# A change to a kernel

A Trainium2 kernel in Tile for eight cores. Each change is traced through the code before it is run; then its result is given, and at the end why.

## The inputs

From the reference program:

~~~python
kernel_name = 'mk_vit_tower_postln_d1_tok_img768_r4_ef3a3f'
~~~

The reference program's inputs, by name, type and shape, before any split over the cores:

~~~text
x: bfloat16 [32, 3, 64, 64]
L0_tok_W: bfloat16 [192, 768]
L0_tok_b: bfloat16 [192]
L0_attn_in_proj_w: bfloat16 [4, 768, 192]
L0_attn_conv_w: bfloat16 [4, 384, 4]
L0_attn_conv_b: bfloat16 [4, 384]
L0_attn_x_proj_w: bfloat16 [4, 44, 384]
L0_attn_dt_proj_w: bfloat16 [4, 384, 12]
L0_attn_dt_proj_b: bfloat16 [4, 384]
L0_attn_A_log: bfloat16 [4, 384, 16]
L0_attn_D_param: bfloat16 [4, 384]
L0_attn_out_proj_w: bfloat16 [4, 192, 384]
L0_attn_ln_g: bfloat16 [4, 192]
L0_attn_ln_b: bfloat16 [4, 192]
L0_ffn_Wr: bfloat16 [8, 192]
L0_ffn_Wi: bfloat16 [8, 768, 192]
L0_ffn_bi: bfloat16 [8, 768]
L0_ffn_Wo: bfloat16 [8, 192, 768]
L0_ffn_bo: bfloat16 [8, 192]
~~~

## The kernel

This version passes the check below. Parts that the changes do not touch are left out, as marked.

~~~python
import struct
import concourse.bass as bass
import concourse.tile as tile
from concourse import mybir
BF = mybir.dt.bfloat16
F32 = mybir.dt.float32
ACT = mybir.ActivationFunctionType
ALU = mybir.AluOpType
PSUM = bass.MemoryType.PSUM
L = 4
DM = 192
DI = 384
NST = 16
R = 12
NTOK = 64
NH = 2
TT = NTOK // NH
NS = TT // 16
GROUPS = [list(range(8))]
def input_shard_spec():
    ax = ("core_a", "core_b", "hbm")
    return {
        "x": (ax, None, None, None),
        "L0_ffn_Wi": (ax, None, None),
        "L0_ffn_bi": (ax, None),
        "L0_ffn_Wo": (ax, None, None),
    }
def kernel(tc, ins, outs):
    nc = tc.nc
    V, S, G, T = nc.vector, nc.scalar, nc.gpsimd, nc.tensor
# ... lines 31 to 34 left out
    with ExitStack() as ctx:
        const = ctx.enter_context(tc.tile_pool(name="const", bufs=1))
        xr = const.tile([12, 4096], BF, name="xr")
        tokw = const.tile([96, 2, 768], BF, name="tokw")
        inw = const.tile([128, 6, DM], BF, name="inw")
        convw = const.tile([128, L, 3, 4], BF, name="convw")
        xpw = const.tile([44, L, DI], BF, name="xpw")
        dtw = const.tile([128, L, 3, R], BF, name="dtw")
        dtb = const.tile([128, L, 3], BF, name="dtb")
        cb = const.tile([128, L, 3], BF, name="cb")
        alog = const.tile([128, L, 3, NST], BF, name="alog")
        dpar = const.tile([128, L, 3], BF, name="dpar")
        lng = const.tile([96, L, 2], BF, name="lng")
        lnb = const.tile([96, L, 2], BF, name="lnb")
        rows = const.tile([1, DM], BF, name="rows")
        my_in = const.tile([128, 3, DM], BF, name="my_in")
        my_out = const.tile([96, 2, DI], BF, name="my_out")
        my_outh = const.tile([96, DI], BF, name="my_outh")
        wi = const.tile([128, 6, DM], BF, name="wi")
        wo = const.tile([96, 2, 768], BF, name="wo")
        wr = const.tile([8, DM], BF, name="wr")
        bo = const.tile([8, DM], BF, name="bo")
        wiT = const.tile([128, 2, 768], BF, name="wiT")
        def ld(out, in_, q=nc.sync):
            q.dma_start(out=out, in_=in_)
# ... lines 60 to 84 left out
        EN = mybir.EngineType
        ctx.enter_context(tc.manual_schedule(engines={EN.PE, EN.Activation, EN.DVE, EN.Pool}))
        S.preload_act_table_set("natural_log_exp_and_others")
        hsend = [const.tile([97, 2, TT], BF, name=f"hsend{h}") for h in range(NH)]
        hall = [const.tile([128, 8, 2, TT], BF, name=f"hall{h}") for h in range(NH)]
        identf = const.tile([128, 128], F32, name="identf")
        ident = const.tile([128, 128], BF, name="ident")
        G.memset(identf[:], 0.0)
        G.affine_select(out=identf[:], in_=identf[:], compare_op=ALU.not_equal, fill=1.0, base=0,
                        pattern=[[-1, 128]], channel_multiplier=1)
        V.tensor_copy(ident[:], identf[:])
        ones = const.tile([1, NTOK], BF, name="ones")
        V.memset(ones[:], 1.0)
        nmean = const.tile([96, 96], BF, name="nmean")
        V.memset(nmean[:], -1.0 / DM)
        ones97 = const.tile([97, 96], BF, name="ones97")
        V.memset(ones97[:], 1.0)
        onesf = const.tile([96, 96], F32, name="onesf")
        V.memset(onesf[:], 1.0)
        eps = const.tile([128, 1], F32, name="eps")
# ... lines 105 to 107 left out
        xpad, dA, dblS, sqt = [], [], [], []
        for h in range(NH):
            xp_ = const.tile([128, 3, NS, 19], BF, name=f"xpad{h}")
            V.memset(xp_[:], 0.0)
            xpad.append(xp_)
            da_ = const.tile([128, 3, NST, NS, 16], F32, name=f"dA{h}")
            G.memset(da_[:, :, :, :, 0], 0.0)
            dA.append(da_)
            dblS.append(const.tile([32, TT], BF, name=f"dblS{h}"))
            sq_ = const.tile([97, 2, TT], BF, name=f"sqt{h}")
# ... lines 118 to 123 left out
        tokT = const.tile([128, 6, DM], BF, name="tokT")
        pT = const.tile([128, 2, 4, 3, 16], BF, name="pT")
        inwT = const.tile([96, 2, 768], BF, name="inwT")
        xpwT = const.tile([128, L, 3, 32], BF, name="xpwT")
        dtwT = const.tile([44, L, 3, 128], BF, name="dtwT")
        wcT = const.tile([128, L, 3, DI], BF, name="wcT")
        cdbT = const.tile([3, L, 2, 128], BF, name="cdbT")
        diag = const.tile([128, L, 3, 128, 5], BF, name="diag")
        identE = const.tile([128, 128, 5], BF, name="identE")
        cw5 = const.tile([128, L, 3, 5], BF, name="cw5")
        eA = const.tile([128, L, 3, NST], F32, name="eA")
        woT = const.tile([128, 6, DM], BF, name="woT")
        wrT = const.tile([96, 2, 8], F32, name="wrT")
        wshi = const.tile([96, 2 * DI], BF, name="wshi")
        walli = const.tile([96, 8, 2 * DI], BF, name="walli")
        wsho = const.tile([128, 3, 96], BF, name="wsho")
        wallo = const.tile([128, 8, 3, 96], BF, name="wallo")
        x0f = const.tile([96, 2, NTOK], F32, name="x0f")
        xT0 = const.tile([96, 2, NTOK], BF, name="xT0")
        hv = const.tile([96, 2, NTOK], F32, name="hv")
        hTf = const.tile([96, 2, NTOK], F32, name="hTf")
        work = ctx.enter_context(tc.tile_pool(name="work", bufs=2))
        big = ctx.enter_context(tc.tile_pool(name="big", bufs=1))
        with ExitStack() as mctx:
            psX = mctx.enter_context(tc.tile_pool(name="psX", bufs=1, space=PSUM))
            psB = mctx.enter_context(tc.tile_pool(name="psB", bufs=2, space=PSUM))
            pm_, py_, zo_ = [], [], []
            for h in range(NH):
                pm_.append(psX.tile([128, 512], F32, name=f"pm{h}"))
                py_.append(psX.tile([128, 512], F32, name=f"py{h}"))
                zo_.append(psX.tile([128, 512], F32, name=f"zo{h}"))
            tt = lambda e, o, a, b, op: e.tensor_tensor(out=o, in0=a, in1=b, op=op)
            sel = const.tile([32, NST], BF, name="sel")
            sel2 = const.tile([32, 2, 128], BF, name="sel2")
            selc = const.tile([32, 2], F32, name="selc")
            xr2 = const.tile([12, 4, 4, 256], BF, name="xr2")
            pp = psB.tile([128, 2, 16, 12], BF, name="B", tag="B")
            for hy in range(4):
                (S.copy if hy == 1 else V.tensor_copy)(xr2[:, hy].rearrange("p w (y x) -> p w y x", y=16), xr[:, hy * 1024:(hy + 1) * 1024].rearrange("p (y w x) -> p w y x", y=16, w=4))
            for hy in (0, 2, 1, 3):
                for wx in range(4):
                    for yh in range(2):
                        T.transpose(pp[:, yh, hy * 4 + wx, :], xr2[:, hy, wx, yh * 128:(yh + 1) * 128], ident[0:12, 0:12])
            V.tensor_copy(pT[:].rearrange("p h b c t -> p h t (b c)"), pp[:])
            V.tensor_copy(identE[:], ident[:].unsqueeze(2).to_broadcast([128, 128, 5]))
            for k in range(6):
                cc, yh = k // 2, k % 2
                if k % 3 == 0:
                    tw = (py_[1] if k else zo_[1])[:, 0:288].bitcast(BF).rearrange("p (k d) -> p k d", k=3)
                for e in range(2):
                    src = tokw[:, e, :].rearrange("p (y x c) -> p c y x", y=16, x=16)[:, cc, yh * 8:(yh + 1) * 8, :]
                    T.transpose(tw[:, k % 3, e * 96:(e + 1) * 96], src, ident[0:96, 0:96])
                if k == 2:
                    S.copy(tokT[:, 0:3, :], tw)
                if k == 5:
                    V.tensor_copy(tokT[:, 3:6, :], tw)
            blkI = const.tile([3, 3, TT], BF, name="blkI")
            V.tensor_copy(blkI[:], ident[0:3, 0:3].unsqueeze(2).to_broadcast([3, 3, TT]))
            def prep_sel():
                V.tensor_tensor(out=sel[:], in0=ident[0:32, 0:16], in1=ident[0:32, 16:32], op=ALU.add)
                V.reduce_sum(selc[:, 0:1], identf[0:32, 0:16], axis=mybir.AxisListType.X)
                V.reduce_sum(selc[:, 1:2], identf[0:32, 16:32], axis=mybir.AxisListType.X)
                V.tensor_copy(sel2[:], selc[:].unsqueeze(2).to_broadcast([32, 2, 128]))
            def embed():
                t = psB.tile([96, 2, NTOK], F32, name="B", tag="B")
                for c in range(2):
                    for k in range(6):
                        T.matmul(t[:, c, :], lhsT=tokT[:, k, c * 96:(c + 1) * 96], rhs=pT[:, k % 2, :, k // 2, :], start=k == 0, stop=False)
                    T.matmul(t[:, c, :], lhsT=rows[:, c * 96:(c + 1) * 96], rhs=ones[:], start=False, stop=True)
                S.copy(xT0[:], t[:])
                return t
            def prep_in0(s):
                bank = (py_[0], pm_[1])[s]
                t = bank[0:96, 0:384].bitcast(BF).rearrange("p (c e) -> p c e", c=2)
                for c in range(2):
                    for e in range(3):
                        T.transpose(t[:, c, e * 128:(e + 1) * 128], inw[:, s * 3 + e, c * 96:(c + 1) * 96], ident[:])
                return lambda: V.tensor_copy(inwT[:, :, s * DI:(s + 1) * DI], t)
            def prep_cw():
                G.tensor_copy(cw5[:, :, :, 0:4], convw[:])
                G.tensor_copy(cw5[:, :, :, 4], dpar[:])
            def prep_bi():
                G.memset(wiT[96:128], 0.0)
                ld(wiT[96:97, 0, :].rearrange("o (f p) -> o f p", f=6), ins["L0_ffn_bi"].rearrange("o (p f) -> o f p", p=128))
            def prep_diag(l, c, e):
                tt(e, diag[:, l, c], identE[:], cw5[:, l, c, :].unsqueeze(1).to_broadcast([128, 128, 5]), ALU.mult)
            def prep_cdb(l):
                t = (psB.tile([128, 512], F32, name="B", tag="B") if l else zo_[0])[0:3, 0:128].bitcast(BF).rearrange("p (j d) -> p j d", j=2)
                T.transpose(t[:, 0, :], cb[:, l, :], ident[:])
                T.transpose(t[:, 1, :], dtb[:, l, :], ident[:])
                return lambda: S.copy(cdbT[:, l], t)
            def prep_xp():
                t = psB.tile([128, L * 3, 32], BF, name="B", tag="B")
                for l in range(L):
                    for c in range(3):
                        T.transpose(t[:, l * 3 + c, :], xpw[0:32, l, :].rearrange("e (p c) -> e c p", c=3)[:, c, :], ident[0:32, 0:32])
                return lambda: V.tensor_copy(xpwT[:].rearrange("p l c e -> p (l c) e"), t[:])
            def prep_dt(l0, l1):
                t = py_[l0 // 2][:, 0:384].bitcast(BF).rearrange("p (l c d) -> p l c d", l=2, c=3) if l0 else psB.tile([64, 2, 3, 128], BF, name="B", tag="B")
                for l in range(l0, l1):
                    for c in range(3):
                        T.transpose(t[32:44, l - l0, c, :], dtw[:, l, c, :], ident[:])
                return lambda: V.tensor_copy(dtwT[32:44, l0:l1], t[32:44, 0:l1 - l0])
            def prep_wc(l, c, e):
                t = psB.tile([128, DI], F32, name="B", tag="B") if l else (py_[0], py_[1], zo_[1])[c][:, 0:DI]
                T.matmul(t[:], lhsT=xpw[32:44, l, :].rearrange("e (p c) -> e c p", c=3)[:, c, :], rhs=dtwT[32:44, l].rearrange("r e d -> r (e d)"), start=True, stop=True)
                if l == 0:
                    return t
                return lambda: S.copy(wcT[:, l, c, :], t[:])
            def prep_A():
                G.tensor_scalar(out=eA[:], in0=alog[:], scalar1=80.0, scalar2=None, op0=ALU.min)
            def prep_out(bank):
                ta = bank[:, 0:3 * 96].rearrange("p (c d) -> p c d", c=3)
                for c in range(3):
                    for o in range(2):
                        T.matmul(ta[:, c, :], lhsT=my_out[:, o, :].rearrange("e (p c) -> e c p", c=3)[:, c, :], rhs=nmean[:], start=c + o == 0, stop=False, skip_group_check=True)
                    T.matmul(ta[:, c, :], lhsT=my_outh[:].rearrange("e (p c) -> e c p", c=3)[:, c, :], rhs=ident[0:96, 0:96], start=False, stop=True, skip_group_check=True)
                return lambda: S.copy(wsho[:], ta)
            def prep_in_shard():
                t = zo_[1][0:96, 0:DI].bitcast(BF).rearrange("p (c e) -> p c e", c=2)
                for c in range(2):
                    for e in range(3):
                        T.transpose(t[:, c, e * 128:(e + 1) * 128], my_in[:, e, c * 96:(c + 1) * 96], ident[:])
                return lambda: S.copy(wshi[:].rearrange("p (c e) -> p c e", c=2), t)
            cx = ExitStack()
            ccs = {}
            def open_cc():
                ccs["cc"] = cx.enter_context(tc.collective(replica_groups=GROUPS, shared_outs=[walli[:], wallo[:]], sems=2))
            def send_in():
                cc = ccs["cc"]
                ccs["inc"] = cc.remote_dma_broadcast_einops(walli[:], wshi[:], remote_sem=cc.sems[0], repeat="R p f -> S p R f")
            def send_out():
                cc = ccs["cc"]
                ccs["inco"] = cc.remote_dma_broadcast_einops(wallo[:], wsho[:], remote_sem=cc.sems[1], repeat="R p c f -> S p R c f")
            def wait_in():
                ccs["cc"].wait_inc(ccs["cc"].sems[0], ccs["inc"], acquire=[walli[:]])
                cx.close()
            def wait_out():
                ccs["cc"].wait_inc(ccs["cc"].sems[1], ccs["inco"], acquire=[wallo[:]])
            def w_in(l, s, c, e):
                if l == 0:
                    return inwT[:, c, s * DI + e * 128:s * DI + (e + 1) * 128]
                return walli[0:96, 2 * l + s, c * DI + e * 128:c * DI + (e + 1) * 128]
            st = {}
            def layer(l, h):
                pm, py, zo = pm_[h], py_[h], zo_[h]
                seq = lambda a: a.rearrange("p e (s t) -> p e s t", s=NS)
                blk = lambda b, i: b[:, i * 3 * TT:(i + 1) * 3 * TT].rearrange("p (e t) -> p e t", e=3)
# ... lines 272 to 274 left out
                p_sy, p_sg = zo[0:96, 7 * TT:8 * TT], zo[0:96, 6 * TT:7 * TT]
                p_o = zo[0:96, 3 * TT:5 * TT].rearrange("p (c t) -> p c t", c=2)
                p_db = zo[0:32, 5 * TT:6 * TT]
                W = lambda shape, dt_, nm: (big if nm in ("E", "bc", "dtA", "dBu", "hs") else work).tile(shape, dt_, name=nm, tag=f"{nm}{h}")
                q = dict(st=st)
                sgx, sgz = W([128, 3, TT], F32, "sgx"), W([128, 3, TT], F32, "sgz")
                xc, zs, sz, yz, u = (W([128, 3, TT], BF, n) for n in ("xc", "zs", "sz", "yz", "u"))
                sa, sl, su, sm, sr, dt = (W([128, 3, TT], F32, n) for n in ("sa", "sl", "su", "sm", "sr", "dt"))
                E = W([32, NST, TT], BF, "E")
                bc = W([128, 2, NST, TT], BF, "bc")
                dtA = W([128, 3, NST, NS, 15], F32, "dtA")
                dBu, hs = W([128, 3, NST, TT], BF, "dBu"), W([128, 3, NST, TT], BF, "hs")
                X, Xb, Y = W([96, 2, TT], F32, "X"), W([96, 2, TT], BF, "Xb"), W([96, 2, TT], F32, "Y")
                pg, rs, ln, d = W([96, 2, TT], BF if l == L - 1 else F32, "pg"), W([96, TT], F32, "rs"), W([96, TT], F32, "ln"), W([96, 2, TT], BF, "d")
                st[l, h] = (Xb, Y, d)
                if l:
                    pXb, pY, pd = st[l - 1, h]
                pb = {}
                E40 = 2.3538526683702e17
                gb = lambda a: a[:, l, :].unsqueeze(2).to_broadcast([96, 2, TT])
                def proj(s, dst, x, first, last):
                    for c in range(2):
                        for e in range(3):
                            T.matmul(dst[:, e, :], lhsT=w_in(l, s, c, e), rhs=x[:, c, :], start=first and c + e == 0, stop=last and c == 1, skip_group_check=True)
                def initx(e):
                    proj(0, p_xi, pXb if l else xT0[:, :, h * TT:(h + 1) * TT], True, l == 0)
                    for j in range(2):
                        T.matmul(pm[:, (1 + j) * 3 * TT:(2 + j) * 3 * TT], lhsT=cdbT[:, l, j, :], rhs=blkI[:].rearrange("k e t -> k (e t)"), start=False, stop=False, skip_group_check=True)
                def conv(e):
                    for c in range(3):
                        for k in range(4):
                            T.matmul(seq(p_cv)[:, c], lhsT=diag[:, l, c, :, k], rhs=xpad[h][:, c, :, k:k + 16], start=False, stop=k == 3, skip_group_check=True)
                def wdt(eng):
                    for c in range(3):
                        for e in range(3):
                            T.matmul(p_dt[:, e, :], lhsT=wcT[:, l, c, e * 128:(e + 1) * 128], rhs=xc[:, c, :], start=False, stop=c == 2, skip_group_check=True)
                def xproj(e):
                    for c in range(3):
                        T.matmul(p_db, lhsT=xpwT[:, l, c, :], rhs=xc[:, c, :], start=False, stop=c == 2, skip_group_check=True)
                def expand(j):
                    pb[j] = psB.tile([128, NST, TT], F32, name="B", tag="B")
                    T.matmul(pb[j][:], lhsT=sel2[:, j, :], rhs=E[:], start=True, stop=True)
                def mk_dtA(c, n0, n1, e):
                    tt(e, dtA[:, c, n0:n1], seq(dt[:])[:, c, :, 1:16].unsqueeze(1).to_broadcast([128, n1 - n0, NS, 15]),
                       eA[:, l, c, n0:n1].unsqueeze(2).unsqueeze(3).to_broadcast([128, n1 - n0, NS, 15]), ALU.mult)
                def mk_dA(c, n0, n1):
                    act(dA[h][:, c, n0:n1, :, 1:16], dtA[:, c, n0:n1], ACT.Exp, scale=-1.0)
                def scan(c, n0, n1):
                    V.tensor_tensor_scan(out=hs[:, c, n0:n1].rearrange("p n t -> p (n t)"),
                                         data0=dA[h][:, c, n0:n1].rearrange("p n s t -> p (n s t)"),
                                         data1=dBu[:, c, n0:n1].rearrange("p n t -> p (n t)"),
                                         initial=0.0, op0=ALU.mult, op1=ALU.add)
                def skip_D(e):
                    for c in range(3):
                        T.matmul(p_y[:, c, :], lhsT=diag[:, l, c, :, 4], rhs=xc[:, c, :], start=c == 0, stop=False, skip_group_check=True)
                def ysum(c, n0, n1):
                    for n in range(n0, n1):
                        T.matmul(p_y[:, c, :], lhsT=ident[:], rhs=dBu[:, c, n, :], start=False, stop=n == NST - 1, skip_group_check=True)
                def oproj(c0, c1):
                    for c in range(c0, c1):
                        for o in range(2):
                            T.matmul(p_o[:, o, :], lhsT=wallo[:, 2 * l + o, c, :], rhs=yz[:, c, :], start=False, stop=c == 2, skip_group_check=True)
                def ssum(e):
                    for c in range(2):
                        T.matmul(p_ss, lhsT=ones97[:], rhs=sqt[h][:, c, :], start=False, stop=c == 1, skip_group_check=True)
                def mk_X(e):
                    if l:
                        tt(e, X[:], pY[:], pd[:], ALU.add)
                    else:
                        tt(e, X[:], x0f[:, :, h * TT:(h + 1) * TT], gb(lnb), ALU.add)
                def mk_Y(e):
                    if l < L - 1:
                        tt(e, Y[:], X[:], lnb[:, l + 1, :].unsqueeze(2).to_broadcast([96, 2, TT]), ALU.add)
                    else:
                        tt(e, Y[:], X[:], x0f[:, :, h * TT:(h + 1) * TT], ALU.add)
                        for c in range(2):
                            T.matmul(p_sy, lhsT=onesf[:], rhs=Y[:, c, :], start=False, stop=c == 1, skip_group_check=True)
                def center():
                    V.scalar_tensor_tensor(out=Y[:], in0=p_sy.unsqueeze(1).to_broadcast([96, 2, TT]), scalar=-1.0 / DM, in1=Y[:], op0=ALU.mult, op1=ALU.add)
                def mk_pg(e):
                    tt(V, pg[:], p_o, gb(lng), ALU.mult)
                    if l == L - 1:
                        for c in range(2):
                            T.matmul(p_sg, lhsT=ones97[0:96], rhs=pg[:, c, :], start=False, stop=c == 1, skip_group_check=True)
                def mk_d(e):
                    tt(V, d[:], pg[:], rs[:].unsqueeze(1).to_broadcast([96, 2, TT]), ALU.mult)
                pc = W([96, 2, TT], F32, "pc") if l == L - 1 else None
                def fin0():
                    V.scalar_tensor_tensor(out=pc[:], in0=p_sg.unsqueeze(1).to_broadcast([96, 2, TT]), scalar=-1.0 / DM, in1=pg[:], op0=ALU.mult, op1=ALU.add)
                    tt(V, pc[:], pc[:], rs[:].unsqueeze(1).to_broadcast([96, 2, TT]), ALU.mult)
                    tt(V, hv[:, :, h * TT:(h + 1) * TT], pc[:], Y[:], ALU.add)
                hq = W([96, 2, TT], BF, "hq") if l == L - 1 else None
                p_sq = py[0:96, 4 * TT:5 * TT]
                def fin1():
                    act(hq[:], hv[:, :, h * TT:(h + 1) * TT], ACT.Square)
                def fin2():
                    for c in range(2):
                        T.matmul(p_sq, lhsT=ones97[0:96], rhs=hq[:, c, :], start=c == 0, stop=c == 1)
                def fin3():
                    act(ln[:], p_sq, ACT.Ln, scale=1.0 / DM, bias=eps[0:96])
                    act(rs[:], ln[:], ACT.Exp, scale=-0.5)
                def fin4():
                    rb = rs[:].unsqueeze(1).to_broadcast([96, 2, TT])
                    tt(V, hsend[h][0:96], hv[:, :, h * TT:(h + 1) * TT], rb, ALU.mult)
                    tt(V, hTf[:, :, h * TT:(h + 1) * TT], hv[:, :, h * TT:(h + 1) * TT], rb, ALU.mult)
                stt = V.scalar_tensor_tensor
                half = {"": (0, NST), "a": (0, NST // 2), "b": (NST // 2, NST)}
                f = {
# ... lines 383 to 393 left out
                    "Xb": lambda e: e.tensor_copy(Xb[:], X[:]) if l < L - 1 else None,
                    "Y": mk_Y,
                    "zd": lambda e: proj(1, p_z, pd, False, True) if l else None,
                    "reluz": lambda e: act(sgz[:], p_z, ACT.Relu, bias=1.0, scale=0.025),
                    "expz": lambda e: act(sgz[:], sgz[:], ACT.Exp, scale=-40.0),
                    "lnz": lambda e: act(sgz[:], sgz[:], ACT.Ln, bias=1.0, scale=E40),
                    "exp2z": lambda e: act(sgz[:], sgz[:], ACT.Exp, scale=-1.0),
                    "zs": lambda e: S.copy(zs[:], p_z),
                    "sz": lambda e: tt(e, sz[:], zs[:], sgz[:], ALU.mult),
                    "wdt": wdt,
                    "xproj": xproj,
                    "dblS": lambda e: S.copy(dblS[h][:], p_db),
                    "E": lambda e: tt(e, E[:], dblS[h][:].unsqueeze(1).to_broadcast([32, NST, TT]), sel[:].unsqueeze(2).to_broadcast([32, NST, TT]), ALU.mult),
                    "Abs": lambda e: act(sa[:], p_dt, ACT.Abs),
                    "expd": lambda e: act(sa[:], sa[:], ACT.Exp, scale=-1.0),
                    "su": lambda e: V.tensor_scalar(out=su[:], in0=sa[:], scalar1=1.0, scalar2=1.0, op0=ALU.add, op1=ALU.subtract),
                    "sm": lambda e: stt(out=sm[:], in0=p_dt, scalar=0.0, in1=sa[:], op0=ALU.max, op1=ALU.add),
                    "lnd": lambda e: act(sl[:], sa[:], ACT.Ln, bias=1.0),
                    "sr": lambda e: tt(e, sr[:], sm[:], su[:], ALU.subtract),
                    "dt": lambda e: tt(e, dt[:], sl[:], sr[:], ALU.add),
                    "exB": lambda e: expand(0),
                    "bcB": lambda e: S.copy(bc[:, 0], pb[0][:]),
                    "exC": lambda e: expand(1),
                    "bcC": lambda e: S.copy(bc[:, 1], pb[1][:]),
                    "u": lambda e: tt(e, u[:], dt[:], xc[:], ALU.mult),
                    "skipD": skip_D,
                    "yz01": lambda e: tt(V, yz[:, 0:2], p_y[:, 0:2], sz[:, 0:2], ALU.mult),
                    "yz2": lambda e: tt(V, yz[:, 2], p_y[:, 2], sz[:, 2], ALU.mult),
                    "o01": lambda e: oproj(0, 2),
                    "o2": lambda e: oproj(2, 3),
                    "sq": lambda e: act(sqt[h][0:96], p_o, ACT.Square),
                    "pg": mk_pg,
                    "ss": ssum,
                    "ln": lambda e: act(ln[:], p_ss, ACT.Ln, scale=1.0 / DM),
                    "rs": lambda e: act(rs[:], ln[:], ACT.Exp, scale=-0.5),
                    "d": mk_d,
# ... lines 430 to 440 left out
                return f
            def prep_wi(c, bank):
                t = bank[0:96, 0:DI].bitcast(BF)
                for f in range(6):
                    T.transpose(t[:, f * 128:(f + 1) * 128], wi[:, f, c * 96:(c + 1) * 96], ident[:])
                return lambda: S.copy(wiT[0:96, c, :], t)
            def prep_wo(g, n, bank):
                t = bank[:, 0:n * 96].bitcast(BF).rearrange("p (f d) -> p f d", f=n)
                for f in range(n):
                    for o in range(2):
                        T.transpose(t[:, f, o * 96:(o + 1) * 96], wo[:, o, :].rearrange("e (p f) -> e f p", f=6)[:, g + f, :], ident[0:96, 0:96])
                return lambda: V.tensor_copy(woT[:, g:g + n, :], t) if g else S.copy(woT[:, g:g + n, :], t)
            def prep_wr(bank):
                t = bank[0:96, 496:504].bitcast(BF).rearrange("p (c e) -> p c e", c=2)
                for c in range(2):
                    T.transpose(t[:, c, :], wr[:, c * 96:(c + 1) * 96], ident[0:8, 0:8])
                return lambda: V.tensor_copy(wrT[:], t)
            psb = lambda: psB.tile([128, 512], F32, name="B", tag="B")
            ORDER = [
                ("initx", -0.46, T), ("projd", 0.00, T), ("xpad", 0.36, S), ("conv", 0.65, T),
                ("relux", 1.46, S), ("expx", 1.74, S), ("initz", 0.98, T), ("lnx", 2.05, S),
                ("exp2x", 2.37, S), ("zd", 1.14, T), ("xc", 2.70, V), ("xproj", 2.98, T),
                ("dblS", 3.28, S), ("wdt", 3.08, T), ("reluz", 3.36, S), ("E", 3.66, G),
                ("Abs", 3.55, S), ("expz", 3.68, S), ("expd", 3.86, S), ("lnd", 4.17, S),
                ("sm", 4.17, V), ("su", 4.34, V), ("sr", 4.59, V), ("lnz", 4.35, S),
                ("dt", 4.88, V), ("Xn", 4.91, G), ("exB", 4.76, T), ("bcB", 5.39, S),
                ("dtA0a", 5.21, G), ("dtA2", 5.29, V), ("u", 5.86, V), ("dtA0b", 5.75, G),
                ("skipD", 5.57, T), ("exC", 6.25, T), ("exp2", 5.98, S), ("dtA1", 6.49, G),
                ("dBu1", 7.43, G), ("zs", 6.56, S), ("exp0a", 6.82, S), ("dBu2", 6.26, V),
                ("exp0b", 7.12, S), ("dBu0", 6.60, V), ("scan2b", 7.06, V), ("scan0", 7.65, V),
                ("exp1", 7.67, S), ("bcC", 8.17, S), ("hC2b", 8.81, G), ("scan1", 8.76, V),
                ("exp2z", 9.73, S), ("y2b", 9.51, T), ("hC0", 9.41, G), ("sz", 10.52, G),
                ("hC1", 10.05, V), ("y1", 10.54, T), ("scan2a", 10.38, V), ("y0", 11.08, T),
                ("Y", 11.84, G), ("hC2a", 11.09, V), ("y2a", 11.62, T), ("yz01", 12.23, V),
                ("yz2", 12.37, V), ("o01", 12.49, T), ("o2", 12.65, T), ("sq", 13.05, S),
                ("ss", 13.33, T), ("pg", 13.31, V), ("Xb", 13.47, G), ("ln", 13.66, S),
                ("rs", 13.89, S), ("d", 14.15, V),
            ]
            P = 7.18
            ff = [const.tile([128, 6, 8 * TT], BF, name=f"ff{h}") for h in range(NH)]
            part = [const.tile([96, 2, 8 * TT], BF, name=f"part{h}") for h in range(NH)]
            got = [const.tile([96, 8, 2, TT], BF, name=f"got{h}") for h in range(NH)]
            banks = [[(b, o) for b in (pm_[0], py_[0], zo_[0]) for o in (0, 256)],
                     [(py_[1], 0), (pm_[1], 0), (pm_[0], 0), (py_[0], 0), (zo_[0], 0), (py_[1], 256)]]
            def mm1(h, f):
                b, o = banks[h][f]
                for c in range(2):
                    T.matmul(b[:, o:o + 256].rearrange("p (r t) -> p r t", r=8), lhsT=wiT[:, c, f * 128:(f + 1) * 128], rhs=hall[h][:, :, c, :], start=c == 0, stop=c == 1)
            def gelu(h, f):
                b, o = banks[h][f]
                act(ff[h][:, f, :], b[:, o:o + 256], ACT.Gelu)
            def mm2(h, f):
                for o in range(2):
                    first = f == 0 and (o == 0 or h == 1)
                    T.matmul(pn[h][o], lhsT=woT[:, f, o * 96:(o + 1) * 96], rhs=ff[h][:, f, :], start=first, stop=f == 5, skip_group_check=True)
            fx = ExitStack()
            def send_h(h):
                if h == 0:
                    ccs["h"] = fx.enter_context(tc.collective(replica_groups=GROUPS, shared_outs=[a[0:97] for a in hall], sems=2))
                cc = ccs["h"]
                ccs["h", h] = cc.remote_dma_broadcast_einops(hall[h][0:97], hsend[h][:], remote_sem=cc.sems[h], repeat="R p c t -> S p R c t")
            def wait_h(h):
                ccs["h"].wait_inc(ccs["h"].sems[h], ccs["h", h], acquire=[hall[h][0:97]])
                if h:
                    fx.close()
            wps = []
            def warm(n):
                if not wps:
                    wps.append(psB.tile([128, 512], F32, name="B", tag="B"))
                for _ in range(n):
                    T.matmul(wps[0][:, 0:128], lhsT=ident[:], rhs=wcT[:, 0, 0, 0:128], start=True, stop=True)
            wc0, ev = [], {}
            prog = [
                (3.305, lambda: ev.update(d1=prep_dt(1, 2))),
                (3.9, lambda: ev["d1"]()),
                (P + 1.45, lambda: ev.update(d2=prep_dt(2, 4))),
                (8.77, lambda: ev["d2"]()),
                (2.712, lambda: prep_diag(2, 1, V)),
                (2.713, lambda: prep_diag(2, 2, V)),
                (P + 1.6, lambda: ev.update(cdb1=prep_cdb(1))),
                (P + 2.72, lambda: ev["cdb1"]()),
                (2 * P + 3.25, lambda: ev.update(cdb2=prep_cdb(2))),
                (2 * P + 4.54, lambda: ev["cdb2"]()),
                (4 * P + 3.25, lambda: ev.update(cdb3=prep_cdb(3))),
                (4 * P + 4.54, lambda: ev["cdb3"]()),
                (7 * P + 12.66, lambda: warm(3)),
                (7 * P + 14.16, lambda: send_h(0)),
                (7 * P + 14.161, lambda: wait_h(0)),
# ... lines 529 to 531 left out
                (-2.1, open_cc),
                (-2.0, prep_cw),
                (-0.75, prep_bi),
                (P + 8.77, lambda: prep_diag(2, 0, V)),
                (3.31, lambda: ev.update(o1=prep_out(py_[1]))),
                (4.5, lambda: ev["o1"]()),
                (5.0, send_out),
                (5.6, lambda: ev.update(sh=prep_in_shard())),
                (7.55, lambda: ev["sh"]()),
                (8.9, send_in),
                (-1.95, lambda: prep_diag(0, 0, V)),
                (-1.94, lambda: prep_diag(0, 1, V)),
                (-1.97, lambda: [prep_diag(1, c, G) for c in range(2)]),
                (-1.985, lambda: prep_in0(0)()),
                (-1.8, lambda: prep_diag(0, 2, V)),
                (-1.5, lambda: ev.update(x0=embed())),
                (-1.2, lambda: prep_cdb(0)()),
                (-1.1, lambda: prep_dt(0, 1)()),
                (-1.0, lambda: V.tensor_copy(x0f[:], ev["x0"][:])),
                (-0.9, prep_sel),
                (-0.8, prep_A),
                (-0.79, lambda: prep_diag(1, 2, G)),
                (0.64, lambda: wc0.append(prep_wc(0, 0, None))),
                (0.66, lambda: wc0.extend(prep_wc(0, c, None) for c in (1, 2))),
                (0.67, lambda: ev.update(xp=prep_xp())),
                (0.68, lambda: V.tensor_copy(wcT[:, 0, 0, :], wc0[0])),
                (0.69, lambda: V.tensor_copy(wcT[:, 0, 1, :], wc0[1])),
                (4 * P + 8.77, lambda: prep_diag(3, 0, V)),
                (3 * P + 8.77, lambda: prep_diag(3, 2, V)),
                (0.7, lambda: ev["xp"]()),
                (0.672, lambda: ev.update(in1=prep_in0(1))),
                (2.38, lambda: S.copy(wcT[:, 0, 2, :], wc0[2])),
                (0.705, lambda: ev["in1"]()),
                (0.5, lambda: act(eA[:], eA[:], ACT.Exp)),
                (2 * P + 8.77, lambda: prep_diag(3, 1, V)),
                (13.1, wait_in),
                (12.3, wait_out),
            ]
            for i, (k, t0, t1) in enumerate([(k + j, *t) for k in (1, 3, 5) for j, t in ((0, (1.5, 2.71)), (0, (3.2, 4.53)), (1, (1.5, 2.71)))]):
                prog.append((k * P + t0, lambda i=i: ev.update({i: prep_wc(1 + i // 3, i % 3, S)})))
                prog.append((k * P + t1, lambda i=i: ev[i]()))
            for t0, t1, k, g in [(6.9, 8.66, "wi0", lambda: prep_wi(0, pm_[0])), (8.66, 9.9, "wi1", lambda: prep_wi(1, psb())),
                                 (9.6, 10.0, "wo0", lambda: prep_wo(0, 4, psb())), (12.66, 13.34, "wo1", lambda: prep_wo(4, 2, pm_[0])),
                                 (12.67, 13.35, "wr", lambda: prep_wr(pm_[0]))]:
                prog.append((7 * P + t0, lambda k=k, g=g: ev.update({k: g()})))
                prog.append((7 * P + t1, lambda k=k: ev[k]()))
            for l in range(L):
                for h in range(NH):
                    f = layer(l, h)
                    for n, t, e in ORDER:
                        if l == 0 and n == "initx":
                            t = -0.05
                        if l == 0 and n == "initz":
                            t = max(t, 3.29 if h == 0 else 0.0)
                        if l == 0 and h == 0 and n in ("zd", "reluz", "expz", "lnz"):
                            t += 0.7
                        if l == L - 1 and n == "ss":
                            t = 13.30
                        if l == L - 1 and n == "pg":
                            prog.append((7 * P + 12.375 if h == 0 else 7 * P + t + 0.001, f["center"]))
                        if l == L - 1 and n == "d":
                            for k, dt in enumerate((12.38, 12.6, 13.335, 13.9, 14.151)):
                                prog.append((7 * P + (dt if h == 0 else t + 0.01 * k), f["fin"][k]))
                            continue
                        prog.append(((2 * l + h) * P + t, lambda g=f[n], e=e: g(e)))
            prog.sort(key=lambda e: e[0])
            for _, f in prog:
                f()
            send_h(1)
            wait_h(1)
            S.preload_act_table_set("gelu_and_others")
            pnA = psB.tile([96, 2, 8 * TT], F32, name="B", tag="B")
# ... lines 604 to 608 left out
            lg = const.tile([NTOK, 8], F32, name="lg")
            mx = const.tile([NTOK, 8], F32, name="mx")
            sm2 = const.tile([NTOK, 1], F32, name="sm2")
            ex = const.tile([NTOK, 8], F32, name="ex")
            wgt = const.tile([NTOK, 8], BF, name="wgt")
# ... lines 614 to 637 left out
            wT = const.tile([8, NTOK], BF, name="wT")
# ... lines 639 to 644 left out
            wb = const.tile([96, 8, NTOK], BF, name="wb")
# ... lines 646 to 653 left out
            prod = [const.tile([96, 8, 2, TT], BF, name=f"prod{h}") for h in range(NH)]
# ... lines 655 to 664 left out
            def layernorm(dst, src):
                st = work.tile([NTOK, 6], F32, name="st", tag="st")
                mv = work.tile([NTOK, 3], F32, name="mv", tag="mv")
                V.bn_stats(st[:], src)
                V.bn_aggr(mv[:, 0:2], st[:])
                act(mv[:, 2:3], mv[:, 1:2], ACT.Ln, bias=eps[0:NTOK])
                act(mv[:, 2:3], mv[:, 2:3], ACT.Exp, scale=-0.5)
                V.tensor_scalar(out=dst, in0=src, scalar1=mv[:, 0:1], scalar2=mv[:, 2:3], op0=ALU.subtract, op1=ALU.mult)
            res = const.tile([NTOK, DM], BF, name="res")
            layernorm(res[:], pf)
            every = const.tile([NTOK, 8, DM], BF, name="every")
# ... lines 676 to 681 left out
~~~

## The check

Each version is built for the chip and then run in the instruction-level simulator with its race detector on. The run must end, and the outputs must be finite and agree with the reference within bounds. A version can fail by a data race, a semaphore race, a deadlock, NaN or inf, wrong values, a read of memory that it has not written, or a refusal by the build. The simulator fills memory that was never written with NaN and refuses most reads of bytes that still belong to an earlier tile. Tile gives a tile its slot at its first write; tiles of one tag take their slots in the order in which the code first writes them, while other ready work may be reordered; a deadlock over slots is found when the kernel is built.

## Change 1, to the kernel above

~~~diff
--- before.py
+++ after.py
@@ -153,9 +153,6 @@
                 py_.append(psX.tile([128, 512], F32, name=f"py{h}"))
                 zo_.append(psX.tile([128, 512], F32, name=f"zo{h}"))
             tt = lambda e, o, a, b, op: e.tensor_tensor(out=o, in0=a, in1=b, op=op)
-            sel = const.tile([32, NST], BF, name="sel")
-            sel2 = const.tile([32, 2, 128], BF, name="sel2")
-            selc = const.tile([32, 2], F32, name="selc")
             xr2 = const.tile([12, 4, 4, 256], BF, name="xr2")
             pp = psB.tile([128, 2, 16, 12], BF, name="B", tag="B")
             for hy in range(4):
@@ -179,11 +176,6 @@
                     V.tensor_copy(tokT[:, 3:6, :], tw)
             blkI = const.tile([3, 3, TT], BF, name="blkI")
             V.tensor_copy(blkI[:], ident[0:3, 0:3].unsqueeze(2).to_broadcast([3, 3, TT]))
-            def prep_sel():
-                V.tensor_tensor(out=sel[:], in0=ident[0:32, 0:16], in1=ident[0:32, 16:32], op=ALU.add)
-                V.reduce_sum(selc[:, 0:1], identf[0:32, 0:16], axis=mybir.AxisListType.X)
-                V.reduce_sum(selc[:, 1:2], identf[0:32, 16:32], axis=mybir.AxisListType.X)
-                V.tensor_copy(sel2[:], selc[:].unsqueeze(2).to_broadcast([32, 2, 128]))
             def embed():
                 t = psB.tile([96, 2, NTOK], F32, name="B", tag="B")
                 for c in range(2):
@@ -203,12 +195,12 @@
                 G.tensor_copy(cw5[:, :, :, 0:4], convw[:])
                 G.tensor_copy(cw5[:, :, :, 4], dpar[:])
             def prep_bi():
-                G.memset(wiT[96:128], 0.0)
+                G.memset(wiT[96:128].bitcast(F32), 0.0)
                 ld(wiT[96:97, 0, :].rearrange("o (f p) -> o f p", f=6), ins["L0_ffn_bi"].rearrange("o (p f) -> o f p", p=128))
             def prep_diag(l, c, e):
                 tt(e, diag[:, l, c], identE[:], cw5[:, l, c, :].unsqueeze(1).to_broadcast([128, 128, 5]), ALU.mult)
-            def prep_cdb(l):
-                t = (psB.tile([128, 512], F32, name="B", tag="B") if l else zo_[0])[0:3, 0:128].bitcast(BF).rearrange("p (j d) -> p j d", j=2)
+            def prep_cdb(l, bank):
+                t = bank[0:3, DI:512].bitcast(BF).rearrange("p (j d) -> p j d", j=2)
                 T.transpose(t[:, 0, :], cb[:, l, :], ident[:])
                 T.transpose(t[:, 1, :], dtb[:, l, :], ident[:])
                 return lambda: S.copy(cdbT[:, l], t)
@@ -219,13 +211,15 @@
                         T.transpose(t[:, l * 3 + c, :], xpw[0:32, l, :].rearrange("e (p c) -> e c p", c=3)[:, c, :], ident[0:32, 0:32])
                 return lambda: V.tensor_copy(xpwT[:].rearrange("p l c e -> p (l c) e"), t[:])
             def prep_dt(l0, l1):
-                t = py_[l0 // 2][:, 0:384].bitcast(BF).rearrange("p (l c d) -> p l c d", l=2, c=3) if l0 else psB.tile([64, 2, 3, 128], BF, name="B", tag="B")
+                t = py_[0][:, 0:384].bitcast(BF).rearrange("p (l c d) -> p l c d", l=2, c=3) if l0 else psB.tile([64, 2, 3, 128], BF, name="B", tag="B")
                 for l in range(l0, l1):
                     for c in range(3):
                         T.transpose(t[32:44, l - l0, c, :], dtw[:, l, c, :], ident[:])
                 return lambda: V.tensor_copy(dtwT[32:44, l0:l1], t[32:44, 0:l1 - l0])
-            def prep_wc(l, c, e):
-                t = psB.tile([128, DI], F32, name="B", tag="B") if l else (py_[0], py_[1], zo_[1])[c][:, 0:DI]
+            def prep_wc(l, c, bank=None):
+                if l == 0:
+                    bank = (py_[0], py_[1], zo_[1])[c]
+                t = (bank or psB.tile([128, 512], F32, name="B", tag="B"))[:, 0:DI]
                 T.matmul(t[:], lhsT=xpw[32:44, l, :].rearrange("e (p c) -> e c p", c=3)[:, c, :], rhs=dtwT[32:44, l].rearrange("r e d -> r (e d)"), start=True, stop=True)
                 if l == 0:
                     return t
@@ -275,12 +269,11 @@
                 p_sy, p_sg = zo[0:96, 7 * TT:8 * TT], zo[0:96, 6 * TT:7 * TT]
                 p_o = zo[0:96, 3 * TT:5 * TT].rearrange("p (c t) -> p c t", c=2)
                 p_db = zo[0:32, 5 * TT:6 * TT]
-                W = lambda shape, dt_, nm: (big if nm in ("E", "bc", "dtA", "dBu", "hs") else work).tile(shape, dt_, name=nm, tag=f"{nm}{h}")
+                W = lambda shape, dt_, nm: (big if nm in ("bc", "dtA", "dBu", "hs") else work).tile(shape, dt_, name=nm, tag=f"{nm}{h}")
                 q = dict(st=st)
                 sgx, sgz = W([128, 3, TT], F32, "sgx"), W([128, 3, TT], F32, "sgz")
                 xc, zs, sz, yz, u = (W([128, 3, TT], BF, n) for n in ("xc", "zs", "sz", "yz", "u"))
                 sa, sl, su, sm, sr, dt = (W([128, 3, TT], F32, n) for n in ("sa", "sl", "su", "sm", "sr", "dt"))
-                E = W([32, NST, TT], BF, "E")
                 bc = W([128, 2, NST, TT], BF, "bc")
                 dtA = W([128, 3, NST, NS, 15], F32, "dtA")
                 dBu, hs = W([128, 3, NST, TT], BF, "dBu"), W([128, 3, NST, TT], BF, "hs")
@@ -311,9 +304,11 @@
                 def xproj(e):
                     for c in range(3):
                         T.matmul(p_db, lhsT=xpwT[:, l, c, :], rhs=xc[:, c, :], start=False, stop=c == 2, skip_group_check=True)
-                def expand(j):
-                    pb[j] = psB.tile([128, NST, TT], F32, name="B", tag="B")
-                    T.matmul(pb[j][:], lhsT=sel2[:, j, :], rhs=E[:], start=True, stop=True)
+                def expand(j, n0, n1):
+                    if n0 == 0:
+                        pb[j] = psB.tile([128, NST, TT], F32, name="B", tag="B")
+                    for n in range(n0, n1):
+                        T.matmul(pb[j][:, n, :], lhsT=ident[0:32, j * NST + n:j * NST + n + 1].to_broadcast([32, 128]), rhs=dblS[h][:], start=True, stop=True)
                 def mk_dtA(c, n0, n1, e):
                     tt(e, dtA[:, c, n0:n1], seq(dt[:])[:, c, :, 1:16].unsqueeze(1).to_broadcast([128, n1 - n0, NS, 15]),
                        eA[:, l, c, n0:n1].unsqueeze(2).unsqueeze(3).to_broadcast([128, n1 - n0, NS, 15]), ALU.mult)
@@ -403,17 +398,18 @@
                     "wdt": wdt,
                     "xproj": xproj,
                     "dblS": lambda e: S.copy(dblS[h][:], p_db),
-                    "E": lambda e: tt(e, E[:], dblS[h][:].unsqueeze(1).to_broadcast([32, NST, TT]), sel[:].unsqueeze(2).to_broadcast([32, NST, TT]), ALU.mult),
                     "Abs": lambda e: act(sa[:], p_dt, ACT.Abs),
                     "expd": lambda e: act(sa[:], sa[:], ACT.Exp, scale=-1.0),
-                    "su": lambda e: V.tensor_scalar(out=su[:], in0=sa[:], scalar1=1.0, scalar2=1.0, op0=ALU.add, op1=ALU.subtract),
+                    "su": lambda e: e.tensor_scalar(out=su[:], in0=sa[:], scalar1=1.0, scalar2=1.0, op0=ALU.add, op1=ALU.subtract),
                     "sm": lambda e: stt(out=sm[:], in0=p_dt, scalar=0.0, in1=sa[:], op0=ALU.max, op1=ALU.add),
                     "lnd": lambda e: act(sl[:], sa[:], ACT.Ln, bias=1.0),
                     "sr": lambda e: tt(e, sr[:], sm[:], su[:], ALU.subtract),
                     "dt": lambda e: tt(e, dt[:], sl[:], sr[:], ALU.add),
-                    "exB": lambda e: expand(0),
+                    "exBa": lambda e: expand(0, 0, 8),
+                    "exBb": lambda e: expand(0, 8, 16),
                     "bcB": lambda e: S.copy(bc[:, 0], pb[0][:]),
-                    "exC": lambda e: expand(1),
+                    "exCa": lambda e: expand(1, 0, 8),
+                    "exCb": lambda e: expand(1, 8, 16),
                     "bcC": lambda e: S.copy(bc[:, 1], pb[1][:]),
                     "u": lambda e: tt(e, u[:], dt[:], xc[:], ALU.mult),
                     "skipD": skip_D,
@@ -460,20 +456,21 @@
                 ("initx", -0.46, T), ("projd", 0.00, T), ("xpad", 0.36, S), ("conv", 0.65, T),
                 ("relux", 1.46, S), ("expx", 1.74, S), ("initz", 0.98, T), ("lnx", 2.05, S),
                 ("exp2x", 2.37, S), ("zd", 1.14, T), ("xc", 2.70, V), ("xproj", 2.98, T),
-                ("dblS", 3.28, S), ("wdt", 3.08, T), ("reluz", 3.36, S), ("E", 3.66, G),
-                ("Abs", 3.55, S), ("expz", 3.68, S), ("expd", 3.86, S), ("lnd", 4.17, S),
-                ("sm", 4.17, V), ("su", 4.34, V), ("sr", 4.59, V), ("lnz", 4.35, S),
-                ("dt", 4.88, V), ("Xn", 4.91, G), ("exB", 4.76, T), ("bcB", 5.39, S),
-                ("dtA0a", 5.21, G), ("dtA2", 5.29, V), ("u", 5.86, V), ("dtA0b", 5.75, G),
-                ("skipD", 5.57, T), ("exC", 6.25, T), ("exp2", 5.98, S), ("dtA1", 6.49, G),
-                ("dBu1", 7.43, G), ("zs", 6.56, S), ("exp0a", 6.82, S), ("dBu2", 6.26, V),
-                ("exp0b", 7.12, S), ("dBu0", 6.60, V), ("scan2b", 7.06, V), ("scan0", 7.65, V),
-                ("exp1", 7.67, S), ("bcC", 8.17, S), ("hC2b", 8.81, G), ("scan1", 8.76, V),
-                ("exp2z", 9.73, S), ("y2b", 9.51, T), ("hC0", 9.41, G), ("sz", 10.52, G),
-                ("hC1", 10.05, V), ("y1", 10.54, T), ("scan2a", 10.38, V), ("y0", 11.08, T),
-                ("Y", 11.84, G), ("hC2a", 11.09, V), ("y2a", 11.62, T), ("yz01", 12.23, V),
-                ("yz2", 12.37, V), ("o01", 12.49, T), ("o2", 12.65, T), ("sq", 13.05, S),
-                ("ss", 13.33, T), ("pg", 13.31, V), ("Xb", 13.47, G), ("ln", 13.66, S),
+                ("dblS", 3.28, S), ("wdt", 3.08, T), ("exBa", 3.30, T), ("reluz", 3.36, S),
+                ("Xn", 3.50, G), ("Xb", 3.55, G), ("Y", 3.60, G), ("Abs", 3.55, S),
+                ("expz", 3.68, S), ("expd", 3.86, S), ("lnd", 4.17, S), ("sm", 4.17, V),
+                ("su", 4.20, G), ("lnz", 4.35, S), ("sr", 4.59, G), ("exBb", 4.76, T),
+                ("dt", 4.88, V), ("u", 5.25, V), ("dtA0a", 5.21, G), ("bcB", 5.39, S),
+                ("skipD", 5.57, T), ("exCa", 5.60, T), ("dtA0b", 5.75, G), ("exp0a", 5.98, S),
+                ("dBu0", 6.00, V), ("exCb", 6.25, T), ("dtA2b", 6.30, G), ("scan0a", 6.50, V),
+                ("dtA1", 6.60, G), ("zs", 6.75, S), ("exp0b", 6.82, S), ("dBu2", 7.00, V),
+                ("exp2b", 7.10, S), ("dtA2a", 7.20, G), ("scan0b", 7.30, V), ("scan2b", 7.65, V),
+                ("exp1", 7.67, S), ("bcC", 8.17, S), ("dBu1", 8.20, V), ("scan1", 8.76, V),
+                ("hC0", 8.81, G), ("hC2b", 9.41, G), ("y0", 9.51, T), ("exp2a", 9.57, S),
+                ("exp2z", 9.73, S), ("hC1", 10.05, V), ("scan2a", 10.38, V), ("y2b", 10.50, T),
+                ("sz", 10.52, G), ("y1", 10.54, T), ("hC2a", 11.09, V), ("y2a", 11.62, T),
+                ("yz01", 12.23, V), ("yz2", 12.37, V), ("o01", 12.49, T), ("o2", 12.65, T),
+                ("sq", 13.05, S), ("ss", 13.33, T), ("pg", 13.31, V), ("ln", 13.66, S),
                 ("rs", 13.89, S), ("d", 14.15, V),
             ]
             P = 7.18
@@ -513,16 +510,10 @@
             prog = [
                 (3.305, lambda: ev.update(d1=prep_dt(1, 2))),
                 (3.9, lambda: ev["d1"]()),
-                (P + 1.45, lambda: ev.update(d2=prep_dt(2, 4))),
-                (8.77, lambda: ev["d2"]()),
+                (2 * P + 1.45, lambda: ev.update(d2=prep_dt(2, 4))),
+                (P + 8.77, lambda: ev["d2"]()),
                 (2.712, lambda: prep_diag(2, 1, V)),
                 (2.713, lambda: prep_diag(2, 2, V)),
-                (P + 1.6, lambda: ev.update(cdb1=prep_cdb(1))),
-                (P + 2.72, lambda: ev["cdb1"]()),
-                (2 * P + 3.25, lambda: ev.update(cdb2=prep_cdb(2))),
-                (2 * P + 4.54, lambda: ev["cdb2"]()),
-                (4 * P + 3.25, lambda: ev.update(cdb3=prep_cdb(3))),
-                (4 * P + 4.54, lambda: ev["cdb3"]()),
                 (7 * P + 12.66, lambda: warm(3)),
                 (7 * P + 14.16, lambda: send_h(0)),
                 (7 * P + 14.161, lambda: wait_h(0)),
@@ -532,7 +523,7 @@
                 (-2.1, open_cc),
                 (-2.0, prep_cw),
                 (-0.75, prep_bi),
-                (P + 8.77, lambda: prep_diag(2, 0, V)),
+                (8.77, lambda: prep_diag(2, 0, V)),
                 (3.31, lambda: ev.update(o1=prep_out(py_[1]))),
                 (4.5, lambda: ev["o1"]()),
                 (5.0, send_out),
@@ -545,10 +536,9 @@
                 (-1.985, lambda: prep_in0(0)()),
                 (-1.8, lambda: prep_diag(0, 2, V)),
                 (-1.5, lambda: ev.update(x0=embed())),
-                (-1.2, lambda: prep_cdb(0)()),
+                (-1.2, lambda: prep_cdb(0, zo_[0])()),
                 (-1.1, lambda: prep_dt(0, 1)()),
                 (-1.0, lambda: V.tensor_copy(x0f[:], ev["x0"][:])),
-                (-0.9, prep_sel),
                 (-0.8, prep_A),
                 (-0.79, lambda: prep_diag(1, 2, G)),
                 (0.64, lambda: wc0.append(prep_wc(0, 0, None))),
@@ -559,17 +549,21 @@
                 (4 * P + 8.77, lambda: prep_diag(3, 0, V)),
                 (3 * P + 8.77, lambda: prep_diag(3, 2, V)),
                 (0.7, lambda: ev["xp"]()),
-                (0.672, lambda: ev.update(in1=prep_in0(1))),
+                (0.71, lambda: ev.update(in1=prep_in0(1))),
                 (2.38, lambda: S.copy(wcT[:, 0, 2, :], wc0[2])),
-                (0.705, lambda: ev["in1"]()),
+                (2.706, lambda: ev["in1"]()),
                 (0.5, lambda: act(eA[:], eA[:], ACT.Exp)),
                 (2 * P + 8.77, lambda: prep_diag(3, 1, V)),
                 (13.1, wait_in),
                 (12.3, wait_out),
             ]
-            for i, (k, t0, t1) in enumerate([(k + j, *t) for k in (1, 3, 5) for j, t in ((0, (1.5, 2.71)), (0, (3.2, 4.53)), (1, (1.5, 2.71)))]):
-                prog.append((k * P + t0, lambda i=i: ev.update({i: prep_wc(1 + i // 3, i % 3, S)})))
-                prog.append((k * P + t1, lambda i=i: ev[i]()))
+            for l in range(1, L):
+                k = 2 * l - 1
+                for c, (s0, t1, b) in enumerate([(0, 2.71, None), (0, 2.72, py_[1]), (1, 2.71, None)]):
+                    prog.append(((k + s0) * P + 1.5 + 0.01 * c, lambda l=l, c=c, b=b: ev.update({(l, c): prep_wc(l, c, b)})))
+                    prog.append(((k + s0) * P + t1, lambda l=l, c=c: ev[l, c]()))
+                prog.append((k * P + 1.53, lambda l=l: ev.update({l: prep_cdb(l, py_[1])})))
+                prog.append((k * P + 4.53, lambda l=l: ev[l]()))
             for t0, t1, k, g in [(6.9, 8.66, "wi0", lambda: prep_wi(0, pm_[0])), (8.66, 9.9, "wi1", lambda: prep_wi(1, psb())),
                                  (9.6, 10.0, "wo0", lambda: prep_wo(0, 4, psb())), (12.66, 13.34, "wo1", lambda: prep_wo(4, 2, pm_[0])),
                                  (12.67, 13.35, "wr", lambda: prep_wr(pm_[0]))]:
@@ -585,6 +579,8 @@
                             t = max(t, 3.29 if h == 0 else 0.0)
                         if l == 0 and h == 0 and n in ("zd", "reluz", "expz", "lnz"):
                             t += 0.7
+                        if l == L - 1 and n == "Y":
+                            t = 11.84
                         if l == L - 1 and n == "ss":
                             t = 13.30
                         if l == L - 1 and n == "pg":
~~~

### Trace

1. Hunks in order.
- `sel`, `sel2`, `selc`, `prep_sel` and its entry at -0.9 go.
- `prep_bi` memsets `wiT[96:128].bitcast(F32)`.
- `prep_cdb(l, bank)` uses columns 384:512 of a named bank; `prep_dt(2,4)` moves from `py_[1]` to `py_[0]`; `prep_wc` takes an optional bank.
- Tile `E` goes. `expand(j, n0, n1)` issues one matmul per state, with a broadcast identity column as `lhsT` and `dblS[h]` as `rhs`.
- `su` follows `e`. The `f` keys `exB`/`exC` split in two.
- `ORDER` is retimed: `Xn`, `Xb`, `Y` early, `su` and `sr` on G, channels 0 and 2 in halves.
- `prog`: `d2`, the `cdb` and `wc` entries, `prep_diag(2,0)` and `in1` move; the last layer's `Y` stays at 11.84.

2. Removed names. Does any printed reader remain of `sel`, `sel2`, `selc` or `E`? The old `expand`, the `"E"` entry and `prep_sel` itself were the readers, and all go. The `big` test drops "E". Omitted lines cannot be checked for these names.

3. `prep_bi`. The slice is [32, 2, 768] bf16, 3072 bytes per partition, which becomes [32, 2, 384] F32. It is contiguous and even in length. Pool writes SBUF. The DMA of the bias to partition 96 follows on the same bytes and is ordered by Tile. The bits of 0.0 are the same in both types.

4. `expand` values. For `j=0, n=0`, the stationary is `ident[0:32, 0:1]` repeated over 128 columns, so element [p, m] is 1 only at p=0. The output row for every m is `dblS[0, t]`. For n=7 it is row 7; for `j=1, n=15`, column 31, row 31. The old path formed `E[p,n,t] = dblS[p,t]*(p==n or p==16+n)` and summed the half picked by `sel2[:, j]`, which gives row 16j+n as well. Both operands are bf16, start at partition 0 and have K=32; the output is 128 partitions by 32 F32.

5. Is a zero-step stationary operand legal, and does one `start=True` harm the next? A column step of 0 lies inside the range of -1,023 to 1,024 that the Trainium skill's TensorE page gives for fast weight load. Sixteen outputs of 32 F32 fill exactly 512 columns, one bank. Each `start=True` clears the bits of the bank but not its data, as the PSUM page states, and no column is accumulated twice. After `exBb`, all of n=0..15 is written before `bcB` at 5.39; after `exCb` at 6.25, likewise before `bcC` at 8.17.

6. Slots of tag B (`bufs=2`). With step k at k·7.18, `pb[0]` is first written at 3.30 and last read at 5.39; `pb[1]` at 5.60 and 8.17, which is 0.99 of the next step. Could `exBa`, moved from 4.76 to 3.30, meet two live tiles? At kP+3.30 the previous `pb[1]` was read at kP+0.99. The B tile of `prep_wc(l,0)` runs from 1.50 to 2.71 of odd k, that of `prep_wc(l,2)` from 1.52 to 2.71 of the next. In step 0, `embed` is read at -1.0, `prep_dt(0,1)` at -1.1, and `prep_xp` lives from 0.67 to 0.70. In step 7, `wi1` takes a slot at 8.66 after `bcC` at 8.17, and `wo0` at 9.6. Every release is emitted before the second following allocation, so no engine waits on its own later instruction.

7. Bank `py_[1]`. For l=1, k=1: `prep_wc(1,1,py_[1])` writes columns 0:384 at 8.69, `prep_cdb(1)` transposes into 384:512 at 8.71, and the reads are at 9.90 and 11.71. The bitcast gives 256 bf16, which is 2 × 128. Does a transpose spoil the wc result? It clears bits, not data, and the wc matmul is a finished single group. `skipD` of step 1 comes at P+5.57=12.75 with `start=c == 0`, and clears the bank for `p_y`. For k=3 the borrowing starts at 23.05, after `yz2` of k=1 at 19.55; for k=5 the same gap holds. Even a `p_ss` in this bank would have been read by P+13.66=20.84. The line that places `p_y` is left out, but the printed `prep_dt(1,2)` in `py_[0]` during 3.305–3.9 and `skipD`'s start at 5.57 fit this layout. ACT reading while PE writes one bank is ordered by Tile.

8. Readers of those results. `cdbT[:, 1]` is copied at 11.71 and read by `initx` of layer 1 at 2P-0.46=13.90. `wcT[:, 1, 2]` is copied at 2P+2.71, and `wdt` is at 2P+3.08. `prep_wc(1, …)` at 8.68 reads `dtwT[32:44, 1]`, evacuated at 3.9. `(bank or psB.tile(...))` takes the given tile unless its truth value is false; nothing printed gives a tile such a value.

9. `d2`. The write is at 2P+1.45=15.81 and the read at P+8.77=15.95, in that order. `py_[0]` was last read by step 0's `yz2` at 12.37 (or `ln` at 13.66) and is next started at 2P+5.57=19.93. The first user is `prep_wc(2,0)` at 3P+1.5=23.04.

10. `prep_cdb(0, zo_[0])` now fills 384:512. Does `xproj` with `start=False` at 2.98, ahead of `initz` at 3.29, meet set bits in columns 160:192? The transposes clear the bank's bits and touch other columns, so the first write overwrites. `dblS` reads at 3.28, before `initz`.

11. `in1`: `pm_[1]` is written at 0.71, read at 2.706, and first used by step 1's `initx` at 7.13. The z half of `inwT` is first needed by `initz` at 3.29. `prep_diag(2,0)` at 8.77 has `cw5` and `identE` from the start and serves layer 2.

12. Early `Xn`, `Xb`, `Y`. `X = pY + pd` needs `d` of the previous layer, at 2P-0.21 on that layer's clock, that is -0.21 on this step's clock; 3.50 is later. `Xb` and `Y` have two slots: layer l's write takes the slot of l-2, whose readers belong to l-1. For l<3 `mk_Y` touches SBUF only. At l=3 the PSUM matmul into `p_sy` would be affected, and `t = 11.84` keeps it in place; `center` comes at 7P+12.375 and 7P+13.311.

13. `su`/`sr` on Pool: `sa`, `su`, `sm`, `sr` are F32 in SBUF, while `sm`, which reads `p_dt` in PSUM, stays on V. If Pool kept no intermediate rounding, `sr` would lose only a correction near 1e-7.

14. Chains by halves. Channel 0: `dt` 4.88, `dtA0a` 5.21, `exp0a` 5.98, `dBu0` 6.00, `scan0a` 6.50; `dtA0b` 5.75, `exp0b` 6.82, `scan0b` 7.30; `hC0` 8.81, `y0` 9.51. Channel 2: `dtA2b` 6.30, `exp2b` 7.10, `dBu2` 7.00, `scan2b` 7.65, `hC2b` 9.41, `y2b` 10.50; `dtA2a` 7.20, `exp2a` 9.57, `scan2a` 10.38, `hC2a` 11.09, `y2a` 11.62. Channel 1: `dtA1` 6.60, `exp1` 7.67, `dBu1` 8.20, `scan1` 8.76, `hC1` 10.05, `y1` 10.54. Splitting a scan is sound because `dA[..., 0]` is zero at each segment start. Every producer precedes its reader. The loop that builds keys such as `scan0a` is left out; the table `half` with "", "a", "b" suggests it covers them.

15. Weighing. No printed line yields a fault. The riskiest new access is the per-state broadcast matmul into `pb[j][:, n, :]`, closed by its single `start=True, stop=True` groups over disjoint columns and by `bcB`/`bcC` after both halves. What stays open is the unseen key table and the builder's view of the zero-step `lhsT`. The forecast is a pass.

Verdict before the run: it passes the check (chance of passing: 82 in 100).

### Result

The version passed the check.

## Why change 1 passed

A near version produced NaN or inf:

~~~text
concourse.bass_interp.WorkerFailure: Worker process crashed during simulation: 4 (exit code 1), 5 (exit code 1), 8 (exit code 1)
Worker 4 raised bass_rust.NonfiniteError: py1_224 has 17 nan elements, 0.18446180555555555%
(The other workers' errors are in this exception's `raised`, and on stderr.)
~~~

From that version to this one:

~~~diff
--- before.py
+++ after.py
@@ -212,5 +212,5 @@
                 return lambda: V.tensor_copy(xpwT[:].rearrange("p l c e -> p (l c) e"), t[:])
             def prep_dt(l0, l1):
-                t = py_[l0 // 2][:, 0:384].bitcast(BF).rearrange("p (l c d) -> p l c d", l=2, c=3) if l0 else psB.tile([64, 2, 3, 128], BF, name="B", tag="B")
+                t = py_[0][:, 0:384].bitcast(BF).rearrange("p (l c d) -> p l c d", l=2, c=3) if l0 else psB.tile([64, 2, 3, 128], BF, name="B", tag="B")
                 for l in range(l0, l1):
                     for c in range(3):
@@ -511,6 +511,6 @@
                 (3.305, lambda: ev.update(d1=prep_dt(1, 2))),
                 (3.9, lambda: ev["d1"]()),
-                (P + 1.45, lambda: ev.update(d2=prep_dt(2, 4))),
-                (8.77, lambda: ev["d2"]()),
+                (2 * P + 1.45, lambda: ev.update(d2=prep_dt(2, 4))),
+                (P + 8.77, lambda: ev["d2"]()),
                 (2.712, lambda: prep_diag(2, 1, V)),
                 (2.713, lambda: prep_diag(2, 2, V)),
@@ -524,5 +524,5 @@
                 (-2.0, prep_cw),
                 (-0.75, prep_bi),
-                (P + 8.77, lambda: prep_diag(2, 0, V)),
+                (8.77, lambda: prep_diag(2, 0, V)),
                 (3.31, lambda: ev.update(o1=prep_out(py_[1]))),
                 (4.5, lambda: ev["o1"]()),
~~~

The easiest place to break was the borrowing of `py_[1]` by `prep_wc(1, 1, py_[1])`, which writes F32 into columns 0:384 at P+1.51=8.69. `prep_dt(2, 4)` needs the same 384 words, as bf16, from its transposes until `ev["d2"]()`.

In the near version `py_[l0 // 2]` gave it `py_[1]`, written at P+1.45=8.63 and read at 8.77. The wc matmul at 8.69 fell between the two. Tile keeps the three in code order, so nothing raced: d2 read F32 bits as bf16, and some of those patterns are NaN. The message fits: 17 elements at 0.18446% make 9216, which is the 12·2·3·128 of `t[32:44, 0:l1 - l0]`, in `py1_224`.

The rule comes from the code: where two borrowers write the same bytes, a bank tile borrowed by hand holds only its last writer's data, and no slot is taken for each borrower.

The passing version uses `py_[0]` from 15.81 to 15.95, between step 0's `yz2` at 12.37 and step 2's `skipD` at 19.93. Both edits are needed (not run): `py_[0]` at 8.63 would hit step 0's `p_y`, and `py_[1]` at 15.81 step 1's, if `p_y` lies in `py`, as the trace inferred. Before the change, `prep_wc(1, 1)` took a `psB` tile, so `py_[1]` was free at 8.63.

On a chip. No chip run of this version is shown, and a pass in the simulator leaves that open.

The trace in hindsight. The forecast was right. Step 9 decided it: it put the d2 write at 15.81 and read at 15.95 in `py_[0]`, after 12.37 and before 19.93; step 7 held `py_[1]` for the wc and cdb borrowers from 8.69 to 11.71. Together they close the pair that the near version got wrong, though the trace did not say why d2 had to leave `py_[1]`. Steps 7 and 9 rested on the left-out place of `p_y`, step 14 on the left-out key loop, step 13 on a guess about Pool rounding. The pass settles, for the simulator and build only, the zero-step `lhsT`, the keys and the `su`/`sr` move.

To carry over. When a change lends a hand-assigned PSUM bank to another preparation step, list every borrower of that bank in sorted schedule order and check that none writes the same columns between another's write and its evacuation, against the main computation's use as well.
